# A change to a kernel

A Trainium2 kernel in Tile for eight cores. Each change is traced through the code before it is run; then its result is given, and at the end why.

## The inputs

From the reference program:

~~~python
kernel_name = 'mk_seq_preln_d1_jaxref_r8_46ca5b'
~~~

The reference program's inputs, by name, type and shape, before any split over the cores:

~~~text
L0_attn_x: bfloat16 [8, 512, 128]
L0_attn_Wk: bfloat16 [128, 128]
L0_attn_bk: bfloat16 [128]
L0_attn_Wv: bfloat16 [128, 512]
L0_attn_bv: bfloat16 [512]
L0_attn_Wf: bfloat16 [512, 128]
L0_attn_bf: bfloat16 [128]
L0_ffn_w_q: bfloat16 [128, 512]
L0_ffn_w_k: bfloat16 [128, 512]
L0_ffn_w_gate: bfloat16 [128, 64]
L0_ffn_value_experts: bfloat16 [8, 8, 128, 64]
L0_ffn_output_experts: bfloat16 [8, 8, 64, 128]
~~~

## The kernel

This version passes the check below.

~~~python
from concourse import mybir
F32 = mybir.dt.float32
BF = mybir.dt.bfloat16
HF = mybir.dt.float16
ALU = mybir.AluOpType
ACT = mybir.ActivationFunctionType
AX = mybir.AxisListType
def input_shard_spec():
    return {"L0_attn_x": (("core_a", "core_b", "hbm"), None, None)}
class Plan:
    HOP = 0.19
    def __init__(self, slots):
        self.busy = {e: [] for e in "ADG"}
        self.pe = 0.0
        self.work = {}
        self.slots = {k: [0.0] * n for k, n in slots.items()}
        self.ev = {}
        self.streams = []
    def when(self, *names):
        return max((self.ev.get(n, INF) for n in names), default=0.0)
    def peek(self, eng, cost, after):
        t = after
        for a, b in self.busy[eng]:
            if t + cost <= a:
                break
            t = max(t, b)
        return t
    def op(self, eng, cost, after):
        t = self.peek(eng, cost, after)
        self.busy[eng].append((t, t + cost))
        self.busy[eng].sort()
        return t + cost + self.HOP
    def chain(self, after, *ops):
        for eng, cost in ops:
            after = self.op(eng, cost, after)
        return after
    def rush(self, after, *ops):
        for eng, cost in ops:
            self.op(eng, cost, after)
            after += 0.25 + cost + self.HOP
        return after
    def best(self, after, lean=0.0, **cost):
        e = min(cost, key=lambda e: self.peek(e, cost[e], after) + cost[e] - (lean if e == "G" else 0.0))
        return e, self.op(e, cost[e], after)
    def take(self, tag):
        self.slots[tag].remove(min(self.slots[tag]))
    def give(self, tag, t):
        self.slots[tag].append(t)
    def add(self, prio, gen):
        self.streams.append([prio, gen, next(gen)])
    def start_of(self, req):
        t = max(req[0]() if callable(req[0]) else req[0], self.pe)
        need = {}
        for tag in req[2]:
            need[tag] = need.get(tag, 0) + 1
        for tag, n in need.items():
            have = sorted(self.slots[tag])
            t = max(t, have[n - 1] if len(have) >= n else INF)
        return t
    def run_pe(self, t, cost):
        while cost > 1e-9:
            w = int((t + 8.7) // 3.413)
            slow = 1.6 if w > 4 and self.work.get(w - 1, 0.0) < 1.57 else 1.0
            part = min(cost, ((w + 1) * 3.413 - 8.7 - t) / slow + 1e-6)
            self.work[w] = self.work.get(w, 0.0) + part
            t += part * slow
            cost -= part
        return t
    def run(self):
        while self.streams:
            at = [(self.start_of(x[2]), x[0]() if callable(x[0]) else x[0], i) for i, x in enumerate(self.streams)]
            first = min(at)[0]
            assert first < INF, "no stream can go on"
            t, _, i = min((a for a in at if a[0] <= first + 0.03), key=lambda a: a[1])
            x = self.streams[i]
            for tag in x[2][2]:
                self.take(tag)
            self.pe = self.run_pe(t, x[2][1])
            try:
                x[2] = x[1].send(self.pe + self.HOP)
            except StopIteration:
                del self.streams[i]
INF = float("inf")
PRIO = {
    "pre": [0, -1, 0.5, 0.5],
    "scores1": 1,
    "values1": 2,
    "post1": [0, 0, 0, 0],
    "qk2": [2.4, 2.4, 2.4, 2.4],
    "values2": [2.5, 2.5, 2.5, 2.5],
    "scores2": [2.45, 2.45, 2.45, 2.45],
    "attend2": [3, 3, 3, 3],
    "out2": [3.1, 3.1, 3.1, 3.1],
}
GELU = {1: [0, 1], 2: [2], 3: [3]}
RS_MIN, RS_MAX = 1e-30, 1e25
def kernel(tc, ins, outs):
    nc = tc.nc
    out = outs[0]
    x_d = ins["L0_attn_x"]
    NT = 4
    gdram = [nc.dram_tensor(f"gate_rows{t}", [64, 128], BF) for t in range(NT)]
    from contextlib import ExitStack
    with ExitStack() as es:
        cst = es.enter_context(tc.sbuf_pool(name="cst", bufs=1))
        per = es.enter_context(tc.sbuf_pool(name="per", bufs=1))
        gp = es.enter_context(tc.sbuf_pool(name="gp", bufs=4))
        g1p = es.enter_context(tc.sbuf_pool(name="g1p", bufs=1))
        wk = es.enter_context(tc.sbuf_pool(name="wk", bufs=2))
        pp = es.enter_context(tc.sbuf_pool(name="pp", bufs=6))
        p2p = es.enter_context(tc.sbuf_pool(name="p2p", bufs=10))
        yp = es.enter_context(tc.sbuf_pool(name="yp", bufs=3))
        ps_sc = es.enter_context(tc.psum_pool(name="ps_sc", bufs=2))
        ps_py = es.enter_context(tc.psum_pool(name="ps_py", bufs=3))
        ps_a1 = es.enter_context(tc.psum_pool(name="ps_a1", bufs=3))
        warm_in = cst.tile([128, 512], BF, name="warm_in")
        nc.gpsimd.memset(warm_in[:].bitcast(F32), 0.0)
        def warm(n):
            wt = ps_sc.tile([128, 512], F32, name="warm", tag="sc")
            for _ in range(n):
                nc.tensor.matmul(wt[:], warm_in[:, 0:128], warm_in[:], start=True, stop=True)
        xb = cst.tile([128, NT, 128], BF, name="xb")
        nc.sync.dma_start(out=xb[:, 0, :], in_=x_d[0, 0:128, :])
        nc.sync.dma_start(out=xb[:, 1:NT, :], in_=x_d[0, 128:512, :].rearrange("(t p) d -> p t d", p=128))
        Wk = cst.tile([128, 128], BF, name="Wk")
        nc.scalar.dma_start(out=Wk[:], in_=ins["L0_attn_Wk"][:, :])
        Wv = cst.tile([128, 512], BF, name="Wv")
        nc.sync.dma_start(out=Wv[:], in_=ins["L0_attn_Wv"][:, :])
        bias = cst.tile([128, 768], BF, name="bias")
        nc.gpsimd.memset(bias[:], 0.0)
        nc.scalar.dma_start(out=bias[0:1, 0:128], in_=ins["L0_attn_bk"][:].unsqueeze(0))
        nc.scalar.dma_start(out=bias[0:1, 128:640], in_=ins["L0_attn_bv"][:].unsqueeze(0))
        nc.scalar.dma_start(out=bias[0:1, 640:768], in_=ins["L0_attn_bf"][:].unsqueeze(0))
        e0 = cst.tile([128, 128], BF, name="e0")
        nc.vector.memset(e0[:], 0.0)
        nc.vector.memset(e0[0:1, :], 1.0)
        Wf = cst.tile([128, 4, 128], BF, name="Wf")
        Wf32 = cst.tile([128, 4, 128], F32, name="Wf32")
        Wg = cst.tile([128, 64], BF, name="Wg")
        nc.sync.dma_start(out=Wg[:], in_=ins["L0_ffn_w_gate"][:, :])
        nc.sync.dma_start(out=Wf[:], in_=ins["L0_attn_Wf"][:, :].rearrange("(c p) d -> p c d", p=128))
        Wq2 = cst.tile([128, 512], BF, name="Wq2")
        nc.sync.dma_start(out=Wq2[:], in_=ins["L0_ffn_w_q"][:, :])
        Wk2 = cst.tile([128, 512], BF, name="Wk2")
        nc.sync.dma_start(out=Wk2[:], in_=ins["L0_ffn_w_k"][:, :])
        VE = cst.tile([128, 8, 8, 64], BF, name="VE")
        for e in range(8):
            nc.sync.dma_start(out=VE[:, :, e, :], in_=ins["L0_ffn_value_experts"][e, :, :, :].rearrange("h d k -> d h k"))
        OE = cst.tile([128, 4, 8, 128], BF, name="OE")
        for h in range(8):
            nc.sync.dma_start(
                out=OE[64 * (h % 2) : 64 * (h % 2) + 64, h // 2, :, :],
                in_=ins["L0_ffn_output_experts"][:, h, :, :].rearrange("e k d -> k e d"),
            )
        ones_f = cst.tile([128, 128], F32, name="ones_f")
        nc.vector.memset(ones_f[:], 1.0)
        id_f = cst.tile([128, 128], F32, name="id_f")
        nc.gpsimd.affine_select(
            out=id_f[:], in_=ones_f[:], pattern=[[-1, 128]], compare_op=ALU.is_equal, fill=0.0, base=0, channel_multiplier=1
        )
        id_h = cst.tile([128, 128], HF, name="id_h")
        nc.vector.tensor_copy(id_h[:], id_f[:])
        id_b = cst.tile([128, 128], BF, name="id_b")
        nc.vector.tensor_copy(id_b[:], id_f[:])
        neg4 = cst.tile([128, 4, 128], BF, name="neg4")
        nc.vector.memset(neg4[:].rearrange("p a q -> p (a q)"), 0.0)
        nc.gpsimd.affine_select(
            out=neg4[:], in_=neg4[:], pattern=[[0, 4], [1, 128]], compare_op=ALU.is_ge, fill=-1e30, base=0, channel_multiplier=-1
        )
        mhalf = cst.tile([128, NT], F32, name="mhalf")
        nc.vector.memset(mhalf[:], -0.5)
        QM = [per.tile([128, 4, 4, 128], HF, name=f"QM{t}") for t in range(NT)]
        qM2 = [per.tile([128, 4, 2, 128], BF, name=f"qM2_{t}") for t in range(NT)]
        zero = cst.tile([128, 256], F32, name="zero")
        nc.vector.memset(zero[:], 0.0)
        nc.vector.memset(QM[0][:].rearrange("p s j q -> p (s j q)").bitcast(F32), 0.0)
        for t in (1, 3):
            nc.scalar.copy(
                QM[t][:].rearrange("p s j q -> p (s j q)").bitcast(F32).rearrange("p (a b) -> p a b", a=4),
                zero[:].unsqueeze(1).to_broadcast([128, 4, 256]),
            )
        KT = per.tile([128, NT, 4, 128], HF, name='KT')
        Qx = [per.tile([128, 16, 4, 8], HF, name=f"Qx{t}") for t in range(NT)]
        Kx = [per.tile([128, 16, 4, 8], HF, name=f"Kx{t}") for t in range(NT)]
        Vh = [per.tile([128, 16, 33], BF, name=f"Vh{t}") for t in range(NT)]
        Vl = [per.tile([128, 16, 32], BF, name=f"Vl{t}") for t in range(NT)]
        V2 = [per.tile([128, 8, 65], BF, name=f"V2_{t}") for t in range(NT)]
        def pads(t):
            nc.gpsimd.memset(Qx[t][:, :, 3, :], 0.0)
            nc.gpsimd.memset(Kx[t][:, :, 3, :], 0.0)
            nc.gpsimd.memset(Vh[t][:, :, 32:33], 1.0)
            nc.gpsimd.memset(V2[t][:, :, 64:65], 1.0)
        kT2 = [per.tile([128, 4, 128], BF, name=f"kT2_{t}") for t in range(NT)]
        x2T_ = [per.tile([128, 2, 128], HF, name=f"x2T{t}") for t in range(NT)]
        gm_ = [per.tile([128, 8, 8], BF, name=f"gm{t}") for t in range(NT)]
        gmB = [None] * NT
        xx1 = [per.tile([128, 128], F32, name=f"xx1_{t}") for t in range(NT)]
        xn = [per.tile([128, 128], F32, name=f"xn{t}") for t in range(NT)]
        own = [per.tile([128, 128], BF, name=f"own{t}") for t in range(NT)]
        every = [per.tile([128, 8, 128], BF, name=f"every{t}") for t in range(NT)]
        late = {}
        def rstd_of(var, n, tag):
            ve = wk.tile([128, n], F32, name=f"ve_{tag}", tag=f"ve_{tag}")
            nc.vector.tensor_scalar(ve[:], var, 1e-5, None, op0=ALU.add)
            r = wk.tile([128, n], F32, name=f"r_{tag}", tag=f"r_{tag}")
            late["r23"] = nc.gpsimd.tensor_tensor(r[:], ve[:], mhalf[:, 0:n], op=ALU.pow)
            return r
        o1 = per.tile([128, NT, 16, 32], F32, name="o1")
        o2 = [per.tile([128, 8, 64], BF, name=f"o2_{t}") for t in range(NT)]
        RS = per.tile([128, NT, 24], F32, name="RS")
        mv1 = per.tile([128, NT, 2], F32, name="mv1")
        SLOTS = {"sc": 2, "a1": 3, "py": 3, "p": 6, "p2": 10}
        pl = Plan(SLOTS)
        safe = False
        def copier(e):
            return {"A": nc.scalar.copy, "D": nc.vector.tensor_copy}[e]
        def mm(n):
            return max(n / 1.95, 25) / 1000 + 0.003
        def ln1(ts):
            for t in ts:
                st = wk.tile([128, 6], F32, name="st", tag="st")
                nc.vector.bn_stats(st[:], xb[:, t, :])
                nc.vector.bn_aggr(mv1[:, t, :], st[:])
            return rstd_of(mv1[:, ts[0] : ts[-1] + 1, 1], len(ts), f"ln1{ts[0]}")
        def prologue(t, r1, t0):
            yield t0, 0.0, []
            pads(t)
            x1 = wk.tile([128, 128], F32, name="x1", tag="x1")
            if t == 1:
                with tc.issue_after(late["kt", 0].ins):
                    nc.vector.tensor_scalar(x1[:], xb[:, t, :], mv1[:, t, 0:1], r1, op0=ALU.subtract, op1=ALU.mult)
            else:
                nc.vector.tensor_scalar(x1[:], xb[:, t, :], mv1[:, t, 0:1], r1, op0=ALU.subtract, op1=ALU.mult)
            qx = Qx[t][:]
            xs = wk.tile([128, 2, 128], HF, name="xs", tag="xs")
            nc.vector.tensor_copy(xs[:, 0, :], x1[:])
            nc.vector.tensor_tensor(xs[:, 1, :], x1[:], xs[:, 0, :], op=ALU.subtract)
            xhv = xs[:, 0, :].rearrange("p (h d) -> p h d", d=8)
            if t:
                pl.op("G", 0.38, t0 + 0.5)
            cp = nc.vector.tensor_copy if t == 0 else nc.gpsimd.tensor_copy
            cp(qx[:, :, 0:2, :], xhv.unsqueeze(2).to_broadcast([128, 16, 2, 8]))
            cp(qx[:, :, 2, :], xs[:, 1, :].rearrange("p (h d) -> p h d", d=8))
            nc.gpsimd.tensor_tensor(xx1[t][:], x1[:], xb[:, t, :], op=ALU.add)
            if t == 0:
                tc.no_sync_barrier()
            tx = pl.chain(t0, ("D", 0.6))
            tq = pl.chain(tx, ("D", 0.23) if t == 0 else ("G", 0.57))
            e = yield tx, 2 * mm(128), ["py"]
            pt = ps_py.tile([128, 2, 128], HF, name="pt", tag="py")
            nc.tensor.transpose(pt[:, 0, :], xs[:, 0, :], id_h[:])
            nc.tensor.transpose(pt[:, 1, :], xs[:, 1, :], id_h[:])
            x1T = wk.tile([128, 2, 128], HF, name="x1T", tag="x1T")
            who, tT = pl.best(e, A=0.264, D=0.2)
            copier(who)(x1T[:], pt[:])
            pl.give("py", tT)
            e = yield max(tq, 0), 4 * mm(128), ["py"]
            qs = qx.rearrange("p (s j) a d -> p s (j a d)", s=4)
            pq = ps_py.tile([128, 4, 128], HF, name="pq", tag="py")
            for s in range(4):
                nc.tensor.transpose(pq[:, s, :], qs[:, s, :], id_h[:])
            if t < 2:
                d = e
                for j in range(4):
                    who, tj = pl.best(e, A=0.478, D=0.331)
                    copier(who)(QM[t][32 * j : 32 * j + 32, :, j, :], pq[32 * j : 32 * j + 32, :, :])
                    d = max(d, tj)
                pl.give("py", d)
                pl.ev["QM", t] = d
            else:
                QT = wk.tile([128, 4, 128], HF, name="QT", tag="QT")
                who, d = pl.best(e, A=0.478, D=0.331)
                copier(who)(QT[:], pq[:])
                pl.give("py", d)
                for j in range(4):
                    nc.sync.dma_start(out=QM[t][32 * j : 32 * j + 32, :, j, :], in_=QT[32 * j : 32 * j + 32, :, :])
                pl.ev["QM", t] = d + 3.0
            e = yield tT, 3 * mm(128), ["py"]
            pk = ps_py.tile([128, 128], F32, name="pk", tag="py")
            nc.tensor.matmul(pk[:], x1T[:, 0, :], Wk[:], start=True, stop=False)
            nc.tensor.matmul(pk[:], x1T[:, 1, :], Wk[:], start=False, stop=False)
            nc.tensor.matmul(pk[:], e0[:], bias[:, 0:128], start=False, stop=True)
            kx = Kx[t][:]
            pkv = pk[:].rearrange("p (h d) -> p h d", d=8)
            nc.vector.tensor_copy(kx[:, :, 0:4:2, :], pkv.unsqueeze(2).to_broadcast([128, 16, 2, 8]))
            late["kx", t] = nc.vector.tensor_tensor(kx[:, :, 1, :], pkv, kx[:, :, 0, :], op=ALU.subtract)
            tk = pl.chain(e, ("D", 0.56))
            pl.give("py", tk)
            pl.ev["kx", t] = tk
            if t == 0:
                warm(5)
            e = yield tk, 4 * mm(128), ["py"]
            ks = kx.rearrange("p (s j) a d -> p s (j a d)", s=4)
            pk2 = ps_py.tile([128, 4, 128], HF, name="pk2", tag="py")
            for s in range(4):
                nc.tensor.transpose(pk2[:, s, :], ks[:, s, :], id_h[:])
            who, d = pl.best(e, A=0.478, D=0.331) if t else ("D", pl.op("D", 0.331, e))
            late["kt", t] = copier(who)(KT[:, t, :, :], pk2[:])
            pl.give("py", d)
            pl.ev["KT", t] = d
            e = yield tT, 3 * mm(512), ["py"]
            pv = ps_py.tile([128, 512], F32, name="pv", tag="py")
            nc.tensor.matmul(pv[:], x1T[:, 0, :], Wv[:], start=True, stop=False)
            nc.tensor.matmul(pv[:], x1T[:, 1, :], Wv[:], start=False, stop=False)
            nc.tensor.matmul(pv[:], e0[:], bias[:, 128:640], start=False, stop=True)
            pvv = pv[:].rearrange("p (h d) -> p h d", d=32)
            nc.scalar.copy(Vh[t][:, :, 0:32], pvv)
            nc.vector.tensor_tensor(Vl[t][:], pvv, Vh[t][:, :, 0:32], op=ALU.subtract)
            d = pl.chain(e, ("A", 0.478), ("D", 0.602))
            pl.give("py", d)
            pl.ev["V", t] = d
        units = []
        for t in range(NT):
            for u in range(2):
                for kb in [t] + list(range(t)):
                    for ss in range(2):
                        units.append((t, u, kb, ss))
        P = {}
        def scores1():
            for n, (t, u, kb, ss) in enumerate(units):
                e = yield (lambda t=t, kb=kb: pl.when(("QM", t), ("KT", kb))), mm(512) * (1 + (kb == t)), ["sc", "p"]
                s_ = 2 * u + ss
                sc = ps_sc.tile([128, 4, 128], F32, name="sc", tag="sc")
                nc.tensor.matmul(sc[:], KT[:, kb, s_, :], QM[t][:, s_, :, :], start=True, stop=kb != t)
                if kb == t:
                    nc.tensor.matmul(sc[:], id_b[:], neg4[:], start=False, stop=True)
                p = pp.tile([128, 4, 128], F32, name="p", tag="p")
                nc.scalar.activation(p[:], sc[:], ACT.Exp)
                x = pl.op("A", 0.478, e)
                pl.give("sc", x)
                hi = p[:].bitcast(BF).rearrange("p h (q two) -> p h q two", two=2)[:, :, :, 1]
                lo = pp.tile([128, 4, 128], BF, name="lo", tag="lo")
                who, d = pl.best(x, D=0.602, G=1.217, lean=0.5)
                (nc.gpsimd if who == "G" else nc.vector).tensor_tensor(lo[:], p[:], hi, op=ALU.subtract)
                P[n] = (hi, lo)
                pl.ev["lo", n] = d
        def values1():
            acc = None
            for n, (t, u, kb, ss) in enumerate(units):
                first = kb == t and ss == 0
                lastkb = kb == (t - 1 if t else 0)
                e = yield (lambda n=n, kb=kb: pl.when(("lo", n), ("V", kb))), 12 * 0.028, ["a1"] if first else []
                hi, lo = P.pop(n)
                if first:
                    acc = ps_a1.tile([128, 8, 33], F32, name="acc", tag="a1")
                for j in range(4):
                    h = 8 * u + 4 * ss + j
                    a = 4 * ss + j
                    nc.tensor.matmul(acc[:, a, :], hi[:, j, :], Vh[kb][:, h, :], start=first and j == 0, stop=False, skip_group_check=True)
                    nc.tensor.matmul(acc[:, a, 0:32], hi[:, j, :], Vl[kb][:, h, :], start=False, stop=False, skip_group_check=True)
                for j in range(4):
                    h = 8 * u + 4 * ss + j
                    a = 4 * ss + j
                    nc.tensor.matmul(acc[:, a, :], lo[:, j, :], Vh[kb][:, h, :], start=False, stop=lastkb, skip_group_check=True)
                pl.give("p", e)
                if lastkb and ss == 1:
                    rs = RS[:, t, 8 * u : 8 * u + 8]
                    nc.vector.reciprocal(rs, acc[:, :, 32])
                    nc.vector.tensor_tensor(
                        o1[:, t, 8 * u : 8 * u + 8, :], acc[:, :, 0:32], rs.unsqueeze(2).to_broadcast([128, 8, 32]), op=ALU.mult
                    )
                    d = pl.chain(e, ("D", 0.45))
                    pl.give("a1", d)
                    if u == 1:
                        pl.ev["o1", t] = d
                        if t in last_of:
                            start_post(last_of[t])
        last_of = GELU
        def start_post(ts):
            n = len(ts)
            g = g1p.tile([128, n, 4, 128], F32, name="g", tag=f"g{n}")
            nc.scalar.activation(
                g[:].rearrange("p t c n -> p (t c n)"), o1[:, ts[0] : ts[-1] + 1, :, :].rearrange("p t h d -> p (t h d)"), ACT.Gelu
            )
            d = pl.op("A", 1.283 + 0.5 * n + 1.283, pl.when(*[("o1", t) for t in ts])) - 1.283
            for i, t in enumerate(ts):
                pl.add(PRIO["post1"][t], post1(t, g[:, i, :, :], d))
        wf_ready = []
        def post1(t, g, t0):
            if not wf_ready:
                wf_ready.append(late["r23"])
                with tc.issue_after(wf_ready[0].ins):
                    nc.gpsimd.tensor_copy(Wf32[:], Wf[:])
            if not safe:
                with tc.issue_after(wf_ready[0].ins):
                    nc.gpsimd.memset(qM2[t][:].rearrange("p c j q -> p (c j q)").bitcast(F32), 0.0)
            e = yield t0, 4 * 0.135, ["py"]
            with tc.high_priority():
                pg = ps_py.tile([128, 4, 128], F32, name="pg", tag="py")
                for c in range(4):
                    nc.tensor.transpose(pg[:, c, :], g[:, c, :], id_f[:])
                gT = wk.tile([128, 4, 128], F32, name="gT", tag="gT")
                who, d = pl.best(e, A=0.478, D=0.598)
                copier(who)(gT[:], pg[:])
                pl.give("py", d)
            e = yield d, 1.0, ["py"]
            with tc.high_priority():
                pw = ps_py.tile([128, 128], F32, name="pw", tag="py")
                nc.tensor.matmul(pw[:], e0[:], bias[:, 640:768], start=True, stop=False)
                for c in range(4):
                    nc.tensor.matmul(pw[:], gT[:, c, :], Wf32[:, c, :], start=False, stop=c == 3)
                nc.vector.tensor_tensor(xn[t][:], pw[:], xx1[t][:], op=ALU.add)
                st = wk.tile([128, 6], F32, name="st2", tag="st")
                nc.vector.bn_stats(st[:], xn[t][:])
                mv = wk.tile([128, 2], F32, name="mv2", tag="mv2")
                nc.vector.bn_aggr(mv[:], st[:])
                r = rstd_of(mv[:, 1:2], 1, "ln2")
                x2 = wk.tile([128, 128], F32, name="x2", tag="x2")
                nc.vector.tensor_scalar(x2[:], xn[t][:], mv[:, 0:1], r[:], op0=ALU.subtract, op1=ALU.mult)
                x2s = wk.tile([128, 2, 128], HF, name="x2s", tag="x2s")
                nc.vector.tensor_copy(x2s[:, 0, :], x2[:])
                nc.vector.tensor_tensor(x2s[:, 1, :], x2[:], x2s[:, 0, :], op=ALU.subtract)
                pl.give("py", pl.op("D", 0.2, e))
                d = pl.rush(e, ("D", 0.75), ("G", 0.5), ("D", 0.7))
            e = yield d, 2 * mm(128), ["py"]
            with tc.high_priority():
                pt = ps_py.tile([128, 2, 128], HF, name="pt2", tag="py")
                nc.tensor.transpose(pt[:, 0, :], x2s[:, 0, :], id_h[:])
                nc.tensor.transpose(pt[:, 1, :], x2s[:, 1, :], id_h[:])
                x2T = x2T_[t]
                who, d = pl.best(e, A=0.264, D=0.2)
                copier(who)(x2T[:], pt[:])
                pl.give("py", d)
                pl.ev["x2T", t] = d
            e = yield d, 2 * mm(64), ["py"]
            with tc.high_priority():
                lg = ps_py.tile([128, 8, 8], F32, name="lg", tag="py")
                lgf = lg[:].rearrange("p h e -> p (h e)")
                nc.tensor.matmul(lgf, x2T[:, 0, :], Wg[:], start=True, stop=False)
                nc.tensor.matmul(lgf, x2T[:, 1, :], Wg[:], start=False, stop=True)
                lmax = wk.tile([128, 8], F32, name="lmax", tag="lmax")
                nc.vector.tensor_reduce(lmax[:], lg[:], axis=AX.X, op=ALU.max)
                th = wk.tile([128, 8], F32, name="th", tag="th")
                nc.scalar.activation(th[:], lmax[:], ACT.Tanh, scale=0.5)
                oh = wk.tile([128, 8, 8], F32, name="oh", tag="oh")
                nc.vector.tensor_tensor(oh[:], lg[:], lmax[:].unsqueeze(2).to_broadcast([128, 8, 8]), op=ALU.is_equal)
                gt = wk.tile([128, 8], F32, name="gt", tag="gt")
                nc.vector.tensor_scalar(gt[:], th[:], 0.5, 0.5, op0=ALU.mult, op1=ALU.add)
                gm = gm_[t]
                nc.vector.tensor_tensor(gm[:], oh[:], gt[:].unsqueeze(2).to_broadcast([128, 8, 8]), op=ALU.mult)
                d = pl.rush(e, ("D", 0.13))
                pl.give("py", d + 0.2)
                d = pl.rush(d, ("A", 0.1), ("D", 0.3))
                pl.ev["gm", t] = d
            e = yield d, mm(128), ["py"]
            with tc.high_priority():
                pgm = ps_py.tile([64, 128], BF, name="pgm", tag="py")
                nc.tensor.transpose(pgm[:], gm[:].rearrange("p h e -> p (h e)"), id_b[:])
                gmT = wk.tile([64, 128], BF, name="gmT", tag="gmT")
                nc.vector.tensor_copy(gmT[:], pgm[:])
                d = pl.op("D", 0.13, e)
                pl.give("py", d)
                nc.sync.dma_start(out=gdram[t][:, :], in_=gmT[:])
                gmB[t] = gp.tile([128, 4, 8, 128], BF, name=f"gmB{t}", tag="gmB")
                for h2 in range(2):
                    src = gdram[t][:, :].rearrange("(hp two e) n -> two hp (e n)", two=2, e=8)[h2, :, :]
                    nc.sync.dma_start(
                        out=gmB[t][64 * h2 : 64 * h2 + 64, :, :, :].rearrange("p hp e n -> p hp (e n)"), in_=src.partition_broadcast(64)
                    )
                pl.ev["gmB", t] = d + 8.5
        def prio(name):
            return lambda: PRIO[name][now.get(name, 0)]
        now = {}
        def qk2():
            for t in range(NT):
                now["qk2"] = t
                x2T = x2T_[t]
                for W in (Wq2, Wk2):
                    e = yield (lambda t=t: pl.when(("x2T", t))), 4 * mm(128), ["py"]
                    pq = ps_py.tile([128, 4, 128], F32, name="pq2", tag="py")
                    for c in range(4):
                        nc.tensor.matmul(pq[:, c, :], W[:, 128 * c : 128 * c + 128], x2T[:, 0, :], start=True, stop=True)
                    if W is Wk2:
                        who, d = pl.best(e, A=0.478, D=0.598)
                        copier(who)(kT2[t][:], pq[:])
                        pl.ev["k2", t] = d
                    else:
                        d = e
                        for j in range(2):
                            who, dj = pl.best(e, A=0.478, D=0.598)
                            copier(who)(qM2[t][64 * j : 64 * j + 64, :, j, :], pq[64 * j : 64 * j + 64, :, :])
                            d = max(d, dj)
                        pl.ev["q2", t] = d
                    pl.give("py", d)
        def values2():
            for t in range(NT):
                now["values2"] = t
                x2T = x2T_[t]
                def gmv(h, t=t):
                    return gm_[t][:, h, :].unsqueeze(1).to_broadcast([128, 64, 8])
                va = None
                G = [None, None]
                tG = [0.0, 0.0]
                vend = 0.0
                for step in ("Y0", "Y1", "Y2", "Y3", "Y4", "Y5", "V0", "Y6", "Y7", "V1"):
                    h = int(step[1])
                    if step[0] == "Y":
                        e = yield (lambda t=t: pl.when(("gm", t))), mm(512), ["py"]
                        if h % 4 == 0:
                            G[h // 4] = wk.tile([128, 4, 64, 8], BF, name="G", tag="G")
                        py = ps_py.tile([128, 64, 8], F32, name="py", tag="py")
                        nc.tensor.matmul(py[:], x2T[:, 0, :], VE[:, h, :, :].rearrange("p e k -> p k e"), start=True, stop=True)
                        Gh = G[h // 4][:, h % 4, :, :]
                        direct = pl.peek("D", 0.602, e) + 0.602
                        ta = pl.peek("A", 0.478, e) + 0.478 + pl.HOP
                        via = min(pl.peek("D", 0.335, ta) + 0.335, pl.peek("G", 1.05, ta) + 1.05)
                        if direct <= via - 0.5:
                            nc.vector.tensor_tensor(Gh, py[:], gmv(h), op=ALU.mult)
                            d = pl.op("D", 0.602, e)
                            pl.give("py", d)
                        else:
                            Y = yp.tile([128, 64, 8], BF, name="Y", tag="Y")
                            nc.scalar.copy(Y[:], py[:])
                            d = pl.op("A", 0.478, e)
                            pl.give("py", d)
                            who, d = pl.best(d, D=0.335, G=1.05, lean=0.4)
                            (nc.gpsimd if who == "G" else nc.vector).tensor_tensor(Gh, Y[:], gmv(h), op=ALU.mult)
                        tG[h // 4] = max(tG[h // 4], d)
                    else:
                        e = yield tG[h], 8 * mm(256), ["a1"] if h == 0 else []
                        if h == 0:
                            va = ps_a1.tile([128, 8, 64], F32, name="va", tag="a1")
                        for x in range(8):
                            nc.tensor.matmul(
                                va[:, 4 * h : 4 * h + 4, :], id_b[:], G[h][:, :, :, x], start=h == 0 and x == 0, stop=x == 7, skip_group_check=True
                            )
                        if h == 1:
                            who, d = pl.best(e, A=0.478, D=0.598)
                            copier(who)(V2[t][:, :, 0:64], va[:])
                            pl.give("a1", d)
                            pl.ev["V2", t] = d
        units2 = [(t, u, kb) for t in range(NT) for u in range(2) for kb in range(t + 1)]
        P2 = {}
        def scores2():
            for n, (t, u, kb) in enumerate(units2):
                now["scores2"] = t
                e = yield (lambda t=t, kb=kb: pl.when(("q2", t), ("k2", kb))), 2 * mm(256), ["sc", "p2"]
                sc = ps_sc.tile([128, 4, 128], F32, name="sc2", tag="sc")
                for c_ in range(2):
                    c = 2 * u + c_
                    nc.tensor.matmul(sc[:, 2 * c_ : 2 * c_ + 2, :], kT2[kb][:, c, :], qM2[t][:, c, :, :], start=c_ == 0, stop=True, skip_group_check=True)
                p = p2p.tile([128, 4, 128], BF, name="p2", tag="p2")
                nc.scalar.activation(p[:], sc[:], ACT.Exp, scale=0.125)
                d = pl.op("A", 0.478, e)
                pl.give("sc", d)
                if kb == t:
                    nc.gpsimd.affine_select(
                        out=p[:], in_=p[:], pattern=[[0, 4], [1, 128]], compare_op=ALU.is_ge, fill=0.0, base=0, channel_multiplier=-1
                    )
                    d = pl.op("G", 0.58, d)
                P2[n] = p
                pl.ev["p2", n] = d
        def attend2():
            acc = None
            for n, (t, u, kb) in enumerate(units2):
                now["attend2"] = t
                e = yield (lambda n=n, kb=kb, t=t: pl.when(("p2", n), ("V2", kb), ("V2", t) if kb == 0 else ("p2", n))), 4 * 0.036, ["a1"] if kb == 0 else []
                p = P2.pop(n)
                if kb == 0:
                    acc = ps_a1.tile([128, 4, 65], F32, name="acc2", tag="a1")
                for c in range(4):
                    nc.tensor.matmul(
                        acc[:, c, :], p[:, c, :], V2[kb][:, 4 * u + c, :], start=kb == 0 and c == 0, stop=kb == t, skip_group_check=True
                    )
                pl.give("p2", e)
                if kb == t:
                    rs = RS[:, t, 16 + 4 * u : 20 + 4 * u]
                    nc.vector.reciprocal(rs, acc[:, :, 64])
                    nc.vector.tensor_tensor(
                        o2[t][:, 4 * u : 4 * u + 4, :], acc[:, :, 0:64], rs.unsqueeze(2).to_broadcast([128, 4, 64]), op=ALU.mult
                    )
                    d = pl.chain(e, ("D", 0.43))
                    pl.give("a1", d)
                    pl.ev["o2", t, u] = d
        def out2():
            for t in range(NT):
                now["out2"] = t
                e = yield (lambda t=t: pl.when(("o2", t, 0), ("o2", t, 1), ("gmB", t))), 4 * mm(128), ["py", "a1"]
                po = ps_py.tile([128, 4, 128], BF, name="po", tag="py")
                for hp in range(4):
                    nc.tensor.transpose(po[:, hp, :], o2[t][:, 2 * hp : 2 * hp + 2, :].rearrange("p a k -> p (a k)"), id_b[:])
                if t == NT - 1 and not safe:
                    warm(1)
                pf = ps_a1.tile([128, 128], F32, name="pf", tag="a1")
                for hp in range(4):
                    og = yp.tile([128, 8, 128], BF, name="og", tag="og")
                    nc.vector.tensor_tensor(og[:], po[:, hp, :].unsqueeze(1).to_broadcast([128, 8, 128]), gmB[t][:, hp, :, :], op=ALU.mult)
                    d = pl.op("D", 0.602, e)
                    if hp == 3:
                        pl.give("py", d)
                    e2 = yield d, 8 * mm(128), []
                    for x in range(8):
                        nc.tensor.matmul(pf[:], og[:, x, :], OE[:, hp, x, :], start=hp == 0 and x == 0, stop=hp == 3 and x == 7)
                nc.vector.tensor_tensor(own[t][:], pf[:], xn[t][:], op=ALU.add)
                pl.give("a1", pl.op("D", 0.2, e2))
                if not safe and t < NT - 1:
                    send(t)
        def send(t):
            with tc.collective(replica_groups=[list(range(8))], shared_outs=[every[t][:]], sems=1) as cc:
                (recv,) = cc.sems
                cc.remote_dma_broadcast_einops(every[t][:], own[t][:], remote_sem=recv, repeat="R p f -> S p R f")
                cc.wait_inc(recv, 16, acquire=[every[t][:]])
            nc.sync.dma_start(out=out[:, 128 * t : 128 * t + 128, :].rearrange("r p d -> p r d"), in_=every[t][:])
        ones_b = cst.tile([128, 128], BF, name="ones_b")
        nc.gpsimd.memset(ones_b[:], 1.0)
        nc.gpsimd.memset(QM[2][:].rearrange("p s j q -> p (s j q)").bitcast(F32), 0.0)
        flag = per.tile([128, 2], BF, name="flag")
        flags = per.tile([128, 8, 2], BF, name="flags")
        bad_i = per.tile([1, 1], mybir.dt.int32, name="bad_i")
        def guard():
            e = yield (lambda: pl.when(("o2", NT - 1, 0), ("o2", NT - 1, 1))), 0.0, []
            allr = RS[:].rearrange("p t c -> p (t c)")
            c1 = wk.tile([128, 24 * NT], F32, name="c1", tag="c1")
            nc.vector.tensor_scalar(c1[:], allr, RS_MIN, None, op0=ALU.is_ge)
            c2 = wk.tile([128, 24 * NT], F32, name="c2", tag="c2")
            nc.vector.scalar_tensor_tensor(c2[:], allr, RS_MAX, c1[:], op0=ALU.is_le, op1=ALU.mult)
            okp = wk.tile([128, 1], BF, name="okp", tag="okp")
            nc.vector.tensor_reduce(okp[:], c2[:], axis=AX.X, op=ALU.min)
            e = yield pl.chain(e, ("D", 0.4)), 0.05, ["py"]
            cnt = ps_py.tile([128, 1], F32, name="cnt", tag="py")
            nc.tensor.matmul(cnt[:], ones_b[:], okp[:], start=True, stop=True)
            nc.vector.tensor_scalar(flag[:], cnt[:].to_broadcast([128, 2]), 127.5, None, op0=ALU.is_lt)
            pl.give("py", pl.op("D", 0.1, e))
            with tc.collective(replica_groups=[list(range(8))], shared_outs=[flags[:]], sems=1) as cc:
                (recv,) = cc.sems
                cc.remote_dma_broadcast_einops(flags[:], flag[:], remote_sem=recv, repeat="R p f -> S p R f")
                cc.wait_inc(recv, 16, acquire=[flags[:]])
            m4 = wk.tile([1, 4, 2], F32, name="m4", tag="m4")
            nc.gpsimd.tensor_tensor(m4[:], flags[0:1, 0:4, :], flags[0:1, 4:8, :], op=ALU.add)
            nc.gpsimd.tensor_tensor(m4[:, 0:2, :], m4[:, 0:2, :], m4[:, 2:4, :], op=ALU.add)
            nc.gpsimd.tensor_tensor(m4[:, 0, :], m4[:, 0, :], m4[:, 1, :], op=ALU.add)
            nc.gpsimd.tensor_copy(bad_i[:], m4[:, 0, 0:1])
        def row_softmax(srow, w, scale, prob, rs):
            m = wk.tile([128, 1], F32, name="m", tag="m")
            nc.vector.tensor_reduce(m[:], srow, axis=AX.X, op=ALU.max)
            nc.vector.tensor_scalar(m[:], m[:], -scale, None, op0=ALU.mult)
            l = wk.tile([128, 1], F32, name="l", tag="l")
            nc.scalar.activation(prob, srow, ACT.Exp, scale=scale, bias=m[:], accum_out=l[:])
            nc.vector.reciprocal(rs[:], l[:])
        def safe1():
            for t in range(NT):
                w = 128 * (t + 1)
                for h in range(16):
                    s_, j = h // 4, h % 4
                    yield 0.0, 1.0, []
                    sc = ps_sc.tile([128, 512], F32, name="sc", tag="sc")
                    nc.tensor.matmul(
                        sc[:, 0:w].rearrange("p (t k) -> p t k", k=128), QM[t][:, s_, j, :], KT[:, 0 : t + 1, s_, :], start=True, stop=False
                    )
                    nc.tensor.matmul(sc[:, w - 128 : w], neg4[:, 0, :], id_b[:], start=False, stop=True)
                    p = pp.tile([128, 512], F32, name="p", tag="p")
                    rs = wk.tile([128, 1], F32, name="rs", tag="rs")
                    row_softmax(sc[:, 0:w], w, 1.0, p[:, 0:w], rs)
                    pt = ps_py.tile([128, NT, 128], F32, name="ptf", tag="py")
                    for kb in range(t + 1):
                        nc.tensor.transpose(pt[:, kb, :], p[:, 128 * kb : 128 * kb + 128], id_f[:])
                    pT = pp.tile([128, NT, 128], F32, name="pTf", tag="p")
                    nc.vector.tensor_copy(pT[:, 0 : t + 1, :], pt[:, 0 : t + 1, :])
                    hi = pT[:].bitcast(BF).rearrange("p h (q two) -> p h q two", two=2)[:, :, :, 1]
                    lo = pp.tile([128, NT, 128], BF, name="lo", tag="lo")
                    nc.vector.tensor_tensor(lo[:, 0 : t + 1, :], pT[:, 0 : t + 1, :], hi[:, 0 : t + 1, :], op=ALU.subtract)
                    acc = ps_a1.tile([128, 32], F32, name="acc", tag="a1")
                    for kb in range(t + 1):
                        nc.tensor.matmul(acc[:], hi[:, kb, :], Vh[kb][:, h, 0:32], start=kb == 0, stop=False)
                        nc.tensor.matmul(acc[:], hi[:, kb, :], Vl[kb][:, h, :], start=False, stop=False)
                        nc.tensor.matmul(acc[:], lo[:, kb, :], Vh[kb][:, h, 0:32], start=False, stop=kb == t)
                    nc.vector.tensor_scalar(o1[:, t, h, :], acc[:], rs[:], None, op0=ALU.mult)
                pl.ev["o1", t] = 0.0
                if t in last_of:
                    start_post(last_of[t])
        def safe2():
            for t in range(NT):
                w = 128 * (t + 1)
                for h in range(8):
                    c, j = h // 2, h % 2
                    yield (lambda t=t: pl.when(("q2", t), ("k2", t), ("V2", t))), 1.0, []
                    sc = ps_sc.tile([128, 512], F32, name="sc2", tag="sc")
                    for kb in range(t + 1):
                        nc.tensor.matmul(sc[:, 128 * kb : 128 * kb + 128], qM2[t][:, c, j, :], kT2[kb][:, c, :], start=kb == 0, stop=False)
                    nc.tensor.matmul(sc[:, w - 128 : w], neg4[:, 0, :], id_b[:], start=False, stop=True)
                    p = p2p.tile([128, 512], BF, name="p2", tag="p2")
                    rs = wk.tile([128, 1], F32, name="rs", tag="rs")
                    row_softmax(sc[:, 0:w], w, 0.125, p[:, 0:w], rs)
                    pt = ps_py.tile([128, NT, 128], BF, name="ptb", tag="py")
                    for kb in range(t + 1):
                        nc.tensor.transpose(pt[:, kb, :], p[:, 128 * kb : 128 * kb + 128], id_b[:])
                    pT = p2p.tile([128, NT, 128], BF, name="pTb", tag="p2")
                    nc.vector.tensor_copy(pT[:, 0 : t + 1, :], pt[:, 0 : t + 1, :])
                    acc = ps_a1.tile([128, 64], F32, name="acc2", tag="a1")
                    for kb in range(t + 1):
                        nc.tensor.matmul(acc[:], pT[:, kb, :], V2[kb][:, h, 0:64], start=kb == 0, stop=kb == t)
                    nc.vector.tensor_scalar(o2[t][:, h, :], acc[:], rs[:], None, op0=ALU.mult)
                    if h % 4 == 3:
                        pl.ev["o2", t, h // 4] = 0.0
        def pre(t, t0):
            yield (lambda: max(t0, pl.when(("kx", 0)) - 0.2)), 0.0, []
            yield (lambda: pl.when(("KT", 0)) - 0.4), 0.0, []
            if t not in late:
                if t == 1:
                    r = ln1([1])
                else:
                    with tc.issue_after(late["kt", 0].ins):
                        r = ln1([2, 3])
                    d = pl.chain(t0, ("D", 0.62), ("G", 0.66))
                    pl.op("G", 0.55 + 4 * 0.45, d)
                    pl.op("A", 1.9, t0 - 2.0)
                for i in [1] if t == 1 else [2, 3]:
                    late[i] = r[:, i - 2 : i - 1] if i > 1 else r
            yield from prologue(t, late[t], t0 + 1.0)
        with tc.manual_schedule(engines={mybir.EngineType.PE}):
            warm(10)
            ra = ln1([0])
            pl.add(-2, prologue(0, ra[:, 0:1], 3.2))
            for t in (1, 2, 3):
                pl.add(PRIO["pre"][t], pre(t, 5.6 + t))
            pl.add(PRIO["scores1"], scores1())
            pl.add(PRIO["values1"], values1())
            for i, stream in enumerate((qk2, values2, scores2, attend2, out2)):
                pl.add(prio(stream.__name__), stream())
            pl.add(-1, guard())
            pl.run()
        safe = True
        tc.no_sync_barrier()
        bad = nc.values_load(bad_i[0:1, 0:1], min_val=0, max_val=8)
        with tc.If(bad != 0, preferred_fallthrough_block=False):
            pl = Plan(SLOTS)
            pl.ev.update({("QM", t): 0.0 for t in range(NT)})
            with tc.manual_schedule(engines={mybir.EngineType.PE}):
                pl.add(1, safe1())
                pl.add(2, safe2())
                pl.add(3, out2())
                pl.add(2.4, qk2())
                pl.add(2.5, values2())
                pl.run()
            for t in range(NT - 1):
                send(t)
        send(NT - 1)
~~~

## The check

Each version is built for the chip and then run in the instruction-level simulator with its race detector on. The run must end, and the outputs must be finite and agree with the reference within bounds. A version can fail by a data race, a semaphore race, a deadlock, NaN or inf, wrong values, a read of memory that it has not written, or a refusal by the build. The simulator fills memory that was never written with NaN and refuses most reads of bytes that still belong to an earlier tile. Tile gives a tile its slot at its first write; tiles of one tag take their slots in the order in which the code first writes them, while other ready work may be reordered; a deadlock over slots is found when the kernel is built. The race detector takes semaphore waits and drains, with what follows from them, as order. Queue order serves between TensorE's matmuls and transposes, except in the row-tile case below; on another engine it does not order a compute instruction's write after an earlier compute instruction's read, whatever the distance. It also counts as data races, when nothing orders them, two engines on one PSUM bank and 32-partition quadrant, reads included; two matmuls from different row tiles of one tiling mode into one bank and quadrant; and two Pool instructions in which different Q7 cores both read or both write the same 16 partitions, the cores being counted from each operand's start partition. A wait on an engine's compute instruction covers its earlier compute instructions. Most reads of SBUF or PSUM bytes last written under another tensor's name are refused, padding included.

## Change 1, to the kernel above

~~~diff
--- before.py
+++ after.py
@@ -82,17 +82,18 @@
                 del self.streams[i]
 INF = float("inf")
 PRIO = {
-    "pre": [0, -1, 0.5, 0.5],
-    "scores1": 1,
-    "values1": 2,
-    "post1": [0, 0, 0, 0],
-    "qk2": [2.4, 2.4, 2.4, 2.4],
-    "values2": [2.5, 2.5, 2.5, 2.5],
-    "scores2": [2.45, 2.45, 2.45, 2.45],
-    "attend2": [3, 3, 3, 3],
-    "out2": [3.1, 3.1, 3.1, 3.1],
+    "pre": [0.1, -0.06, 0.37, 0.86],
+    "scores1": -0.83,
+    "values1": 2.94,
+    "post1": [1.33, 1.62, 0.95, -0.94],
+    "qk2": [-0.74, 3.41, 3.4, -0.95],
+    "values2": [2.02, 1.47, -0.63, 1.13],
+    "scores2": [1.53, 3.64, 3.22, 2.4],
+    "attend2": [1.54, 0.31, 3.5, 1.74],
+    "out2": [3.86, 3.86, 2.53, 2.13],
 }
-GELU = {1: [0, 1], 2: [2], 3: [3]}
+START = [0.0, 5, 5, 10.09]
+GELU = {0: [0], 1: [1], 2: [2], 3: [3]}
 RS_MIN, RS_MAX = 1e-30, 1e25
 def kernel(tc, ins, outs):
     nc = tc.nc
@@ -104,10 +105,10 @@
     with ExitStack() as es:
         cst = es.enter_context(tc.sbuf_pool(name="cst", bufs=1))
         per = es.enter_context(tc.sbuf_pool(name="per", bufs=1))
-        gp = es.enter_context(tc.sbuf_pool(name="gp", bufs=4))
+        gp = es.enter_context(tc.sbuf_pool(name="gp", bufs=3))
         g1p = es.enter_context(tc.sbuf_pool(name="g1p", bufs=1))
         wk = es.enter_context(tc.sbuf_pool(name="wk", bufs=2))
-        pp = es.enter_context(tc.sbuf_pool(name="pp", bufs=6))
+        pp = es.enter_context(tc.sbuf_pool(name="pp", bufs=8))
         p2p = es.enter_context(tc.sbuf_pool(name="p2p", bufs=10))
         yp = es.enter_context(tc.sbuf_pool(name="yp", bufs=3))
         ps_sc = es.enter_context(tc.psum_pool(name="ps_sc", bufs=2))
@@ -209,7 +210,7 @@
         o2 = [per.tile([128, 8, 64], BF, name=f"o2_{t}") for t in range(NT)]
         RS = per.tile([128, NT, 24], F32, name="RS")
         mv1 = per.tile([128, NT, 2], F32, name="mv1")
-        SLOTS = {"sc": 2, "a1": 3, "py": 3, "p": 6, "p2": 10}
+        SLOTS = {"sc": 2, "a1": 3, "py": 3, "p": 8, "p2": 10}
         pl = Plan(SLOTS)
         safe = False
         def copier(e):
@@ -240,7 +241,7 @@
                 pl.op("G", 0.38, t0 + 0.5)
             cp = nc.vector.tensor_copy if t == 0 else nc.gpsimd.tensor_copy
             cp(qx[:, :, 0:2, :], xhv.unsqueeze(2).to_broadcast([128, 16, 2, 8]))
-            cp(qx[:, :, 2, :], xs[:, 1, :].rearrange("p (h d) -> p h d", d=8))
+            late["qx", t] = cp(qx[:, :, 2, :], xs[:, 1, :].rearrange("p (h d) -> p h d", d=8))
             nc.gpsimd.tensor_tensor(xx1[t][:], x1[:], xb[:, t, :], op=ALU.add)
             if t == 0:
                 tc.no_sync_barrier()
@@ -368,7 +369,7 @@
         last_of = GELU
         def start_post(ts):
             n = len(ts)
-            g = g1p.tile([128, n, 4, 128], F32, name="g", tag=f"g{n}")
+            g = g1p.tile([128, n, 4, 128], F32, name="g", tag=f"g{ts[0]}")
             nc.scalar.activation(
                 g[:].rearrange("p t c n -> p (t c n)"), o1[:, ts[0] : ts[-1] + 1, :, :].rearrange("p t h d -> p (t h d)"), ACT.Gelu
             )
@@ -378,7 +379,7 @@
         wf_ready = []
         def post1(t, g, t0):
             if not wf_ready:
-                wf_ready.append(late["r23"])
+                wf_ready.append(late["qx", 3])
                 with tc.issue_after(wf_ready[0].ins):
                     nc.gpsimd.tensor_copy(Wf32[:], Wf[:])
             if not safe:
@@ -575,7 +576,7 @@
         def out2():
             for t in range(NT):
                 now["out2"] = t
-                e = yield (lambda t=t: pl.when(("o2", t, 0), ("o2", t, 1), ("gmB", t))), 4 * mm(128), ["py", "a1"]
+                e = yield (lambda t=t: max(pl.when(("o2", t, 0), ("o2", t, 1), ("gmB", t)), pl.ev["out", t - 3] + 8.5 if t >= 3 else 0.0)), 4 * mm(128), ["py", "a1"]
                 po = ps_py.tile([128, 4, 128], BF, name="po", tag="py")
                 for hp in range(4):
                     nc.tensor.transpose(po[:, hp, :], o2[t][:, 2 * hp : 2 * hp + 2, :].rearrange("p a k -> p (a k)"), id_b[:])
@@ -593,6 +594,7 @@
                         nc.tensor.matmul(pf[:], og[:, x, :], OE[:, hp, x, :], start=hp == 0 and x == 0, stop=hp == 3 and x == 7)
                 nc.vector.tensor_tensor(own[t][:], pf[:], xn[t][:], op=ALU.add)
                 pl.give("a1", pl.op("D", 0.2, e2))
+                pl.ev["out", t] = e2
                 if not safe and t < NT - 1:
                     send(t)
         def send(t):
@@ -712,7 +714,7 @@
             ra = ln1([0])
             pl.add(-2, prologue(0, ra[:, 0:1], 3.2))
             for t in (1, 2, 3):
-                pl.add(PRIO["pre"][t], pre(t, 5.6 + t))
+                pl.add(PRIO["pre"][t], pre(t, START[t]))
             pl.add(PRIO["scores1"], scores1())
             pl.add(PRIO["values1"], values1())
             for i, stream in enumerate((qk2, values2, scores2, attend2, out2)):
~~~

### Trace

1. Hunks in order.
 - `PRIO` gets new numbers for every stream, so TensorE emission order changes. `START` is new. `GELU` becomes one tile per entry.
 - `gp` goes from 4 to 3 buffers (tag `gmB`); `pp` from 6 to 8 (tags `p`, `lo`).
 - `SLOTS["p"]` goes from 6 to 8.
 - `late["qx", t]` records the second Qx copy.
 - The `g` tags become `g0`..`g3`.
 - `wf_ready` takes `late["qx", 3]`.
 - out2's readiness adds `pl.ev["out", t - 3] + 8.5`, and `pl.ev["out", t] = e2` is set.
 - `pre` gets `START[t]`: 5, 5, 10.09.

2. Space, per partition. `p` is 512×4 = 2048 bytes and `lo` is 1024, so two more of each add 6144. `gmB` is 4·8·128·2 = 8192, and one fewer frees 8192. The g tags were `g2` (4096) plus `g1` (2048) = 6144 and are now four of 2048 = 8192, adding 2048. The net is 6144 − 8192 + 2048 = 0, so the SBUF total does not move. PSUM pools are unchanged.

3. Can `late["qx", 3]` be missing when `post1` first runs? `pl.add` calls `next(gen)`, so the lookup happens when values1 emits unit 3 (t=0, u=1, ss=1). The plan by hand:
 - Prologue 0 starts at 3.2. tx = 3.99, tT = 4.71, QM0 = 6.02, kx0 = 6.29, KT0 = 7.27. pv runs 6.56–7.36 and V0 = 9.01.
 - scores1 (−0.83) takes unit 0 at 7.36 and unit 1 at 7.89. The two `sc` slots are then held until 8.75, so prologue 1 slips in at 8.42 and its transposes end at 8.91.
 - Unit 2 runs at 8.91 and unit 3 at 9.44. ScalarE is behind: unit 3's Exp ends no earlier than near 11.3 and `lo` no earlier than about 12.2.
 
 values1 unit 3 is therefore not ready before about 12.4. `pre(3)` needs no slots and no PE time; its last wait before the Qx copies is `t0 + 1.0` = 11.09. From then on its start equals the PE time, and its priority 0.86 beats values1's 2.94 in `min(..., key=lambda a: a[1])`. The copy is recorded before unit 3, so there is no KeyError.

4. Is the new anchor legal? For t=3, `cp` is `nc.gpsimd.tensor_copy`, the same engine as the Wf32 copy and the qM2 memsets. It depends on `xs` for tile 3, whose two-slot tag waits on transposes already emitted and on the subtract and the Qx copies that read an earlier `xs`. No cycle arises. In the safe branch `wf_ready` is already filled, so the anchor is not used there.

5. Does `pl.ev["out", t - 3]` exist? It is evaluated only for t=3. The generator reaches t=3 after t=0 set `pl.ev["out", 0] = e2`, and `e2` is bound inside the hp loop. In the safe branch `pl` is a new Plan, but its own out2 sets the key in the same way. This closes.

6. Four gmB tiles in three slots, main part. values1 has the lowest claim among streams ready together, apart from some late ones. post1(1) exists only after values1 emits tile 1, and a ready post1(0) step at 1.33 beats that. Hence gmB0 comes first. Even if post1(3), at −0.94, passes post1(2), the fourth tile is 2 or 3. It waits for the reads of gmB0 by `og` in out2(0). Those need only gmB0 and earlier PE work; no PE instruction before out2(3), or out2(2), reads the fourth tile. The release comes, even where its readers are written later in the code than the waiting DMA.

7. The same in the safe branch, where the order could differ. safe1 has priority 1 and is always ready. post1(0) at 1.33 and post1(1) at 1.62 therefore stay behind it, while post1(2) at 0.95 runs between the heads of t=3.
 - After safe1 ends, post1(3), post1(0) and post1(1) are ready together and step in that order. Their `pw` steps fall about 1 µs apart, and each keeps its place through `pgm`.
 - The gmB order is thus 2, 3, 0, 1. The fourth is gmB1, and out2(0) needs gmB0, which holds a slot. out2(0) frees it and gmB1 takes it, because slots come from a free pool.
 - Had gmB0 been fourth, out2(0) would have waited on out2(1..3) behind itself on the PE. That order does not occur here. A strict rotation would make gmB1 wait for gmB2 and hang, but the allocator described is a free pool.

8. Other two-slot tags under that interleaving. `gT` gets tiles for 3, 0, 1 before the first `pw` matmul. The third copy waits for `pw` of tile 3, whose PE work needs only the first copy and a `py` bank freed by it. `x2s` behaves alike: its third write waits for `pt2` of tile 3, which depends on nothing that waits for that write. Neither forms a loop.

9. `x1T` in the prologues has two slots for tiles 0..3. The x1T for tile 2 needs pv(0), which ran at 6.56, before prologue 2 began. The x1T for tile 3 needs pv(1) ahead of pk(3) on the PE. Prologue 1 begins at 8.42 with −0.06, against prologue 3 at 11.09 or later with 0.86. pk(3) also needs about 1 µs of DVE and Pool work first. Tile 1 stays ahead.

10. PSUM slots. Each `take` in the plan follows a `give` by code already emitted, so the `sc`, `a1` and `py` tiles that the plan takes slots for never wait on later PE work. `a1` holders (values1, values2's `va`, attend2, `pf`), once they hold the slot, wait on nothing still to come from another stream that needs an `a1` slot: attend2 has V2 of its tile, and out2 both o2 halves, before the slot is taken. Eight `p` slots in the plan match eight physical buffers of `p` and of `lo`.

11. Values. A Gelu per tile writes the same numbers, and separate `g` tags only remove sharing. In the main part, reads of V, KT, QM, V2 and RS are still gated by `pl.when`; guard runs after o2 of tile 3, which follows all RS writes. The accumulation flags are untouched: the first matmul issued in each bank still clears its bits, as the Trainium skill's PSUM page has it for groups that share a bank, and no new group shares a bank. Tile derives the semaphores.

12. Weighing. The riskiest new access is the fourth `gmB` write, closed by out2(0) reading `gmB[t][:, hp, :, :]` from one of the first three tiles. The anchor lookup is closed by priority 0.86 against 2.94. What remains is risk from hand-timed ordering and from the safe branch's slot choice. The forecast is a pass.

Verdict before the run: it passes the check (chance of passing: 82 in 100).

### Result

The version passed the check.

## Why change 1 passed

A near version deadlocked:

~~~text
concourse.bass_interp.DeadlockException: Deadlock detected!
Tile g_2967 (needed by I-2968, InstActivation from kernel.py::373) is waiting for a slot of tag 'g1' of pool 'g1p' (bufs=1); all of that tag's slots are held by g_2549.
If the tiles on a line above must be live at the same time, raise bufs= for their tag or give some of them another tag.
Core 0, ins I-3450, InstActivation from kernel.py::373 deadlocked waiting for instruction I-2968, InstActivation from kernel.py::373 to start in instruction I-3450
Core 0, ins I-3452, InstMatmult from kernel.py::392 deadlocked waiting for instruction I-3450, InstActivation from kernel.py::373 to complete in instruction I-3452
[cut]
~~~

From that version to this one:

~~~diff
--- before.py
+++ after.py
@@ -242,5 +242,5 @@
             cp = nc.vector.tensor_copy if t == 0 else nc.gpsimd.tensor_copy
             cp(qx[:, :, 0:2, :], xhv.unsqueeze(2).to_broadcast([128, 16, 2, 8]))
-            cp(qx[:, :, 2, :], xs[:, 1, :].rearrange("p (h d) -> p h d", d=8))
+            late["qx", t] = cp(qx[:, :, 2, :], xs[:, 1, :].rearrange("p (h d) -> p h d", d=8))
             nc.gpsimd.tensor_tensor(xx1[t][:], x1[:], xb[:, t, :], op=ALU.add)
             if t == 0:
@@ -370,5 +370,5 @@
         def start_post(ts):
             n = len(ts)
-            g = g1p.tile([128, n, 4, 128], F32, name="g", tag=f"g{n}")
+            g = g1p.tile([128, n, 4, 128], F32, name="g", tag=f"g{ts[0]}")
             nc.scalar.activation(
                 g[:].rearrange("p t c n -> p (t c n)"), o1[:, ts[0] : ts[-1] + 1, :, :].rearrange("p t h d -> p (t h d)"), ACT.Gelu
@@ -380,5 +380,5 @@
         def post1(t, g, t0):
             if not wf_ready:
-                wf_ready.append(late["r23"])
+                wf_ready.append(late["qx", 3])
                 with tc.issue_after(wf_ready[0].ins):
                     nc.gpsimd.tensor_copy(Wf32[:], Wf[:])
~~~

The weakest place is the Gelu tile `g`. `GELU` now makes one entry per tile, so `n` is 1 throughout. With `tag=f"g{n}"`, all four tiles would share the one slot of `g1`, since `g1p` has `bufs=1`.

The near version's message shows the result: `g_2967` waits for the slot held by `g_2549`, I-3450 waits for I-2968 to start, and I-3452 waits for I-3450.

The order comes from the safe branch, as the ids below show. There `safe1` has priority 1, `post1` of tiles 0 and 1 has 1.33 and 1.62, and tile 2 has 0.95. Tile 2's transposes (`nc.tensor.transpose(pg[:, c, :], g[:, c, :], id_f[:])`) are thus put on TensorE ahead of tile 0's. Tile 0's `g` is freed only by its own transposes. Tile 1's Gelu waits for that slot, tile 2's Gelu waits behind tile 1's, and TensorE waits for tile 2's Gelu. The message does not name the tile numbers. The other change in the diff, the anchor of the `Wf32` copy, does not appear in the lines shown.

The id gaps bear this out: 418 from `g_2549` to `g_2967`, then 482 from I-2968 to I-3450. `safe1` adds one transpose and three matmuls per head for each further key block, 64 over 16 heads, which is exactly the growth from 418 to 482.

The rule is Tile's, in the message: a tile waits while its tag's slots are held. `tag=f"g{ts[0]}"` gives tags g0 to g3, so no Gelu waits for another tile's transposes.

On a chip. No chip run of this version is shown, and a pass in the simulator leaves that open.

The trace in hindsight. The forecast was decided by steps 6 and 7, on the `gmB` slots. Step 7's safe-branch order (tile 2, then 3, 0, 1) is the order that would have jammed a shared `g` slot. The trace applied it to `gmB`, and in step 8 to `gT` and `x2s`, but not to `g`. Step 11 only says separate tags "only remove sharing" and does not see the deadlock they prevent. So the closest danger was left unexamined.

The pass eases the doubt left in step 7 about a strict rotation of `gmB` slots: the build found no deadlock, though the order in which the `gmB` tiles were written is not printed. It also confirms that `late["qx", 3]` exists at the first `post1`. Several plan times in step 3, such as the Exp end near 11.3, are estimates.

To carry over. When new priorities let a later tile's TensorE reads be emitted before an earlier tile's, check every tag those tiles share, in the fallback branch too, for enough slots to hold all tiles written but not yet read, or else that the reads that free a slot do not stand on TensorE behind work that needs the waiting write.
